# A change to a kernel

A Trainium2 kernel in raw Bass. Each change is traced through the code before it is run; then its result is given, and at the end why.

## The inputs

The reference program's inputs, by name, type and shape:

~~~text
x: float32 [2048, 128]
adj: float32 [2048, 2048]
L0_gnn_W: float32 [128, 128]
L0_gnn_bias: float32 [128]
L0_gnn_b: float32 [1]
L0_ffn_gate_w: float32 [128, 16]
L0_ffn_gate_b: float32 [16]
L0_ffn_w1: float32 [16, 128, 256]
L0_ffn_w2: float32 [16, 128, 256]
L0_ffn_w3: float32 [16, 256, 128]
L1_gnn_W1: float32 [64, 128]
L1_gnn_W2: float32 [64, 64]
L1_gnn_W3: float32 [64, 128]
L1_gnn_U1: float32 [2, 128, 128]
L1_gnn_U2: float32 [2, 128, 128]
L1_gnn_ln_g: float32 [128]
L1_gnn_ln_b: float32 [128]
L1_ffn_Wr: float32 [128, 8]
L1_ffn_br: float32 [8]
L1_ffn_W1: float32 [8, 128, 256]
L1_ffn_b1: float32 [8, 256]
L1_ffn_W2: float32 [8, 256, 128]
L1_ffn_b2: float32 [8, 128]
L1_ffn_gamma: float32 [128]
L1_ffn_beta: float32 [128]
~~~

## The kernel

This version passes the check below. Parts that the changes do not touch are left out, as marked.

~~~python
import math
from contextlib import ExitStack
import concourse.bass as bass
from concourse import mybir
ALU = mybir.AluOpType
ACT = mybir.ActivationFunctionType
F32 = mybir.dt.float32
BF16 = mybir.dt.bfloat16
I32 = mybir.dt.int32
U32 = mybir.dt.uint32
AX_X = mybir.AxisListType.X
P = 128
N = 2048
D = 128
NT = N // P
CH = 512
NC = N // CH
TPC = CH // P
# ... lines 19 to 39 left out
def build(nc, x, adj, L0_gnn_W, L0_gnn_bias, L0_gnn_b, L0_ffn_gate_w, L0_ffn_gate_b, L0_ffn_w1,
# ... lines 41 to 43 left out
    with ExitStack() as ctx:
# ... lines 45 to 49 left out
        big = sb("big", [P, 16384])
        res = sb("res", [P, NT, D])
        xn = sb("xn", [P, NT, D])
        xnT = sb("xnT", [P, N])
# ... lines 54 to 59 left out
        ident = sb("ident", [P, P])
        identb = sb("identb", [P, P], BF16)
        ones = sb("ones", [P, P])
        hacc = sb("hacc", [P, NT, D])
        xa2 = sb("xa2", [P, NT, D])
# ... lines 65 to 67 left out
        bank = ctx.enter_context(nc.psum_tensor("bank", [P, 8, CH], F32))
# ... lines 69 to 87 left out
        def inv_std(ch, ts=slice(0, NT)):
            inv_root(ch, rstd[:, ts], var[:, ts], newt[:, ts])
        def mean_var(ch, ts=slice(0, NT), eps=LN_EPS):
# ... lines 91 to 143 left out
        NB = 4
# ... lines 145 to 595 left out
                def take_xT(m):
                    act.wait_ge(t_done, m + 1)
                    if m >= 2:
                        act.wait_ge(h_done, m - 1)
                    nc.scalar.activation(xsT[:, m % 2, :], bank[:, m % 2, 0:SB], ACT.Copy).then_inc(t_out, 1)
# ... lines 601 to 695 left out
                def turn_x(c):
                    for i in range(TPC):
                        t = c * TPC + i
                        pe.wait_ge(x_done, c * TPC + TPC)
                        mm = nc.tensor.transpose(bank[:, 4 + c % 2, i * P:(i + 1) * P], res[:, t, :], ident[:, :])
                    mm.then_inc(xT_done, 1)
# ... lines 702 to 817 left out
        TOP_P = 0.9
        G = 2
        NG = NT // G
        GW = G * P
        NSEG = (8, 16)
        ROUNDS = (4, 5)
# ... lines 824 to 827 left out
        FIRST = -6.0
# ... lines 829 to 831 left out
        (prob, mk, MT) = carve(2 * G * N, G * N, NT * GW)
        prob = prob.rearrange("p (b s n) -> p b s n", b=2, s=G)
        mk = mk.rearrange("p (s n) -> p s n", s=G)
# ... lines 835 to 838 left out
        ranks = MT[:, 0:N]
        r1s = MT[:, 0:2 * CH].rearrange("p (b n) -> p b n", b=2)
# ... lines 841 to 850 stand in the diff
        cand = sb("cand", [P, 2, G, 64])
        cand1 = cand[:, :, :, :].rearrange("p b s n -> p (b s n)").rearrange("p (s n) -> p s n", s=G)
        top = sb("top", [P, G, 8 * max(ROUNDS)])
        cum = sb("cum", [P, G, 8 * max(ROUNDS)])
        rm8 = sb("rm8", [P, 8])
        negm = sb("negm", [P, 2, G])
        Z = sb("Z", [P, 2, G])
        st = sb("st", [P, 16, G])
        (T_, TB, F_, GE, Q_, FH, V_, SM, LO, HI, THETA, EX, EM, MH, DH) = range(15)
        bt = sb("bt", [P, 13, G])
        (B_R1, B_S1, B_R2, B_S2, B_T2, B_TB, B_TB1, B_TG, B_Y, B_B, B_C, B_U, B_V) = range(13)
        first = sb("first", [P, 1])
# ... lines 863 to 867 left out
        rinv = sb("rinv", [P, NT])
        negb = sb("negb", [P, P], BF16)
        lng = sb("lng", [P, D])
        any4i = sb("any4i", [P, 2 * NG], I32)
        def S(k):
            return st[:, k, :]
        def S1(k, s):
            return st[:, k, s:s + 1]
        def names(prefix, *n):
            return [sem(prefix + "_" + x) for x in n]
        (c_ld, c_ldg, c_wt, c_wt_out, c_xn, c_xT, c_xT_v, c_xT_a, c_kk, c_kk_v, c_kk_a, c_qq, c_qq_v, c_qq_a, c_id,
         c_resb, cch_v) = names(
# ... lines 880 to 899 stand in the diff
# ... lines 900 to 902 left out
        ED, HD = L1_ffn_W1.shape[0], L1_ffn_W1.shape[2]
        HCD = HD // P
# ... lines 905 to 910 left out
        wr, brb = hacc[:, ED + 4, 0:ED], hacc[:, ED + 4, ED:2 * ED]
        r8 = hacc[:, ED + 5, 0:80].rearrange("p (k e) -> p k e", k=10)
        meanb = hacc[:, ED + 6, :]
        hid = prob[:, 0, :, :].rearrange("p s n -> p (s n)").rearrange("p (b u n) -> p b u n", b=2, u=2 * HCD)
# ... lines 915 to 920 left out
        (LG, MX, EX8, RW, LD, M8, SC) = range(7)
# ... lines 922 to 930 stand in the diff
        def chunk_of(ap, c):
            return ap[:, c * CH:(c + 1) * CH]
        def tile_of(ap, t):
            return ap[:, t * P:(t + 1) * P]
        with nc.Block() as block:
# ... lines 936 to 966 left out
            def _(pool):
# ... lines 968 to 981 left out
                def B(k, s):
                    return bt[:, k, s:s + 1]
                def BI(k, s):
# ... lines 985 to 992 stand in the diff
                    nc.gpsimd.tensor_scalar(B(B_TG, s), BI(B_TG, s), 1.0 / SLOPE, None, ALU.mult)
# ... lines 994 to 998 left out
                    nc.gpsimd.tensor_scalar(B(B_V, s), B(B_U, s), ONE, ONE - 9.5 * OCTAVE, ALU.min, ALU.max)
# ... lines 1000 to 1007 stand in the diff
                    nc.gpsimd.tensor_scalar(B(B_C, s), B(B_C, s), -1.0, N + 0.5, ALU.mult, ALU.add)
# ... lines 1009 to 1032 left out
            def _(dve):
# ... lines 1034 to 1036 left out
                def op(ins):
                    ch.mark(ins)
                    return ch.n
# ... lines 1040 to 1045 left out
                def take_xT(n, c):
                    dve.wait_ge(c_xT, n * NC + c + 1)
                    nc.vector.tensor_copy(chunk_of(xnT, c), bank[:, c, :]).then_inc(c_xT_v, 1)
                def take_kk(n, c):
                    dve.wait_ge(c_kk, n * NC + c + 1)
                    nc.vector.tensor_copy(chunk_of(kk, c), bank[:, KB[n][c], :]).then_inc(c_kk_v, 1)
# ... lines 1052 to 1064 left out
                def rest(q):
                    dve.wait_ge(ab_part, 2 * q + 2)
                    nc.vector.tensor_tensor(rows4(r1s[:, q % 2, :]), ab_of(q)[:, :, 1, :], parts[:, 0, q * TPC:(q + 1) * TPC, :],
                                            ALU.subtract
                                            ).then_inc(ab_rest, 1)
                def third(q):
                    dve.wait_ge(ab_mid, q + 1)
                    dve.wait_ge(ab_rest, q + 1)
                    nc.vector.tensor_tensor(flat_parts(2, q), r1s[:, q % 2, :], flat_parts(1, q), ALU.subtract
                                            ).then_inc(ab_fin, 1)
# ... lines 1075 to 1131 left out
                def add_pv(g):
# ... lines 1133 to 1137 left out
                    for s in range(G):
                        nc.vector.scalar_tensor_tensor(
                            out=h[:, g * G + s, :], in0=bank[:, 7, s * P:(s + 1) * P],
# ... lines 1141 to 1147 stand in the diff
                        t = g * G + s
                        nc.vector.scalar_tensor_tensor(out=h[:, t, :], in0=bank[:, 4, s * P:(s + 1) * P],
                                                       scalar=rinv[:, t:t + 1], in1=h[:, t, :], op0=ALU.mult,
                                                       op1=ALU.add).then_inc(rx_added, 1)
# ... lines 1152 to 1161 stand in the diff
                    for s in range(G):
                        op(nc.vector.bn_stats(stats[:, g * G + s, :], h[:, g * G + s, :]))
                def group(n, g):
                    b, gg = g % 2, n * NG + g
# ... lines 1166 to 1178 stand in the diff
                            if s:
# ... lines 1180 to 1185 left out
                                vc = op(nc.vector.max(cg[:, s, 8 * j:8 * j + 8], lowg[:, j * SEG:(j + 1) * SEG]))
# ... lines 1187 to 1198 stand in the diff
                        for s in range(G):
                            since(out_of[s])
                            got[s] = op(nc.vector.max(top[:, s, 8 * r:8 * r + 8], cand2[:, s, :] if n and r else cg[:, s, :]))
                        if r + 1 < ROUNDS[n]:
                            for s in range(G):
                                since(got[s])
# ... lines 1205 to 1210 stand in the diff
                        v = op(nc.vector.tensor_tensor_scan(cum[:, s, 0:R8], ones[:, 0:R8], top[:, s, 0:R8],
# ... lines 1212 to 1216 left out
                    v = op(nc.vector.scalar_tensor_tensor(out=TV, in0=cum[:, :, 0:R8], scalar=4.0, in1=top[:, :, 0:R8],
# ... lines 1218 to 1225 stand in the diff
                        if n and RXG[k] == g:
                            add_rx(k)
                    if n:
# ... lines 1229 to 1243 left out
                        for s in range(G):
# ... lines 1245 to 1247 left out
                            since(f[s])
# ... lines 1249 to 1254 stand in the diff
                    for s in range(G):
# ... lines 1256 to 1261 left out
                    nc.vector.scalar_tensor_tensor(out=fl[:, 0:G], in0=Z[:, b, :], scalar=TOP_P * (1 - SLACK),
                                                   in1=S(SM), op0=ALU.mult, op1=ALU.is_gt).then_inc(flags_up, 1)
                    v = op(nc.vector.tensor_tensor(S(F_), S(SM), S(V_), ALU.subtract))
# ... lines 1265 to 1276 stand in the diff
                            if RXG[k] == g:
                                add_rx(k)
                    dve.wait_ge(flags_sum, gg + 1)
# ... lines 1280 to 1290 left out
                    nc.vector.reciprocal(fsc[:, b, :], S(EM)).then_inc(f_ready, 1)
                row_max(0, 0, 0)
                take_qq(0, 2)
                rest(0)
# ... lines 1295 to 1305 stand in the diff
                dve.wait_ge(c_xT, n * NC + NC)
                nc.vector.tensor_copy(xnT[:, N - CH:N - GW], bank[:, LAST[0], 0:GW]).then_inc(c_xT_v, 1)
                dve.wait_ge(c_kk, n * NC + NC)
                nc.vector.tensor_copy(kk[:, N - CH:N - GW], bank[:, LAST[0], 0:GW]).then_inc(c_kk_v, 1)
# ... lines 1310 to 1315 left out
                    return bank[:, b, :].rearrange("p (t d) -> p t d", t=TPC)
# ... lines 1317 to 1335 stand in the diff
                dve.wait_ge(tq_done, 2 * NG * 4 * G)
# ... lines 1337 to 1361 left out
                dve.wait_ge(d_xT_out, NC + 1)
# ... lines 1363 to 1369 stand in the diff
                dve.wait_ge(d_ex, 1)
# ... lines 1371 to 1377 left out
                nc.vector.tensor_scalar(one[3], r8[:, MX, 0:1], -1.0, None, ALU.mult).then_inc(d_nm, 1)
                dve.wait_ge(d_ex, 2)
                ch.link(nc.vector.reciprocal(one[5], one[4]))
# ... lines 1381 to 1387 stand in the diff
                for k in range(2):
                    nc.vector.tensor_copy(dw1[:, k, :], w1all[:, es[k], :].rearrange("p a h -> p (a h)")
                                          ).then_inc(d_w1, 1)
# ... lines 1391 to 1397 stand in the diff
                for k in range(2):
                    nc.vector.tensor_scalar(dw2s[:, k, :, :].rearrange("p c d -> p (c d)"),
                                            w2all[:, es[k], :].rearrange("p a h -> p (a h)"), one[8 + k], None, ALU.mult
                                            ).then_inc(d_w2, 1)
# ... lines 1402 to 1427 left out
            def _(act):
# ... lines 1429 to 1438 left out
                nc.scalar.activation(wqq[:, :].rearrange("p (r k) -> p r k", r=2),
# ... lines 1440 to 1446 stand in the diff
                def take_qq(n, c):
                    act.wait_ge(c_qq, n * NC + c + 1)
                    nc.scalar.activation(chunk_of(qq, c), bank[:, QB[n][c], :], ACT.Copy).then_inc(c_qq_a, 1)
# ... lines 1450 to 1455 left out
                def exp(n, g, s):
                    b, gg = g % 2, n * NG + g
                    act.wait_ge(nm_ready, gg * G + s + 1)
# ... lines 1459 to 1465 stand in the diff
                    b, gg = g % 2, NG + g
                    act.wait_ge(p_ready, gg * G + s + 1)
                    if k:
                        act.wait_ge(found, 4 * g + (s if g else 2 * s) + 1)
                        t = bt[:, B_T2, s:s + 1]
                    else:
# ... lines 1472 to 1482 stand in the diff
                    act.wait_ge(tq_done, gg * 4 * G + k + 1)
                    if k == 0 and gg:
                        act.wait_ge(pv_done, G * gg)
                    nc.scalar.activation(MT[:, 4 * q:4 * q + 4, s * P:(s + 1) * P],
                                         bank[:, 5 + q % 2, :].rearrange("p (j i) -> p j i", j=4),
                                         ACT.Copy).then_inc(mt_out, 1)
                def take_ab(q):
                    act.wait_ge(ab_done, q + 1)
                    nc.scalar.activation(hacc[:, q * TPC:(q + 1) * TPC, :], ab_of(q)[:, :, 0, :], ACT.Copy
                                         ).then_inc(ab_part, 1)
                    nc.scalar.activation(parts[:, 0, q * TPC:(q + 1) * TPC, :], ab_of(q)[:, :, 1, :], ACT.Copy
                                         ).then_inc(ab_part, 1)
                def second(q):
                    act.wait_ge(ab_rest, q + 1)
                    nc.scalar.activation(parts[:, 1, q * TPC:(q + 1) * TPC, :].rearrange("p t d -> p (t d)"),
# ... lines 1498 to 1509 stand in the diff
                    for s in range(G):
                        nc.scalar.activation(xa2[:, g * G + s, :], bank[:, 7, s * P:(s + 1) * P], ACT.Copy,
                                             scale=fsc[:, g % 2, s:s + 1]).then_inc(xa_out, 1)
# ... lines 1513 to 1515 left out
                second(0)
# ... lines 1517 to 1543 stand in the diff
                nc.scalar.activation(kk[:, N - GW:N], bank[:, LAST[1], 0:GW], ACT.Copy).then_inc(c_kk_a, 1)
                def take_u(p):
                    act.wait_ge(u_done, 2 * p + 2)
                    nc.scalar.activation(xa2[:, p * TPC:(p + 1) * TPC, :],
# ... lines 1548 to 1586 stand in the diff
                                         accum_out=sums4[:, i:i + 1]).then_inc(d_xT_out, 1)
                act.wait_ge(d_nm, 1)
                nc.scalar.activation(r8[:, EX8, :], r8[:, LG, :], ACT.Exp, bias=one[0], accum_out=one[1]
                                     ).then_inc(d_ex, 1)
# ... lines 1591 to 1598 stand in the diff
                        v = c * 2 * HCD + u
                        act.wait_ge(d_h, v + 1)
                        if u == 0 and c >= 2:
                            act.wait_ge(d_y, c - 1)
                        nc.scalar.activation(hid[:, c % 2, u, :], bank[:, v % 4, :], ACT.Gelu,
                                             bias=db1[:, u // HCD, u % HCD:u % HCD + 1]).then_inc(d_hid, 1)
            @block.tensor
            def _(pe):
# ... lines 1607 to 1612 left out
                pe.wait_ge(c_wt_out, 2)
# ... lines 1614 to 1624 stand in the diff
                                     ).then_inc(c_kk, 1)
                def make_qq(n, c):
                    nc.tensor.matmul(bank[:, QB[n][c], :], wqq[:, :], chunk_of(xnT, c), start=True, stop=True
                                     ).then_inc(c_qq, 1)
                def logits(n, g, s, ready=None):
# ... lines 1630 to 1639 left out
                def rx_tile(b, i, t):
                    for jt in range(NT):
                        for k in range(3):
                            mm = nc.tensor.matmul(bank[:, b, i * P:(i + 1) * P], adjT[:, jt, t * P:(t + 1) * P],
                                                  parts[:, k, jt, :], start=(jt == 0 and k == 0),
                                                  stop=(jt == NT - 1 and k == 2))
                    return mm
                def rx_first(u):
# ... lines 1648 to 1664 stand in the diff
                        pe.wait_ge(rx_added, G * g)
                    else:
                        pe.wait_ge(sp_part, 12)
# ... lines 1668 to 1670 left out
                def make_ab(q):
                    if q >= 2:
                        pe.wait_ge(ab_rest, q - 1)
                    b = 4 + 2 * (q % 2)
                    for i in range(TPC):
                        o = (i % 2) * STEPS * D
                        mm = nc.tensor.matmul(bank[:, b + i // 2, o:o + STEPS * D], tile_of(xnT, q * TPC + i),
                                              UT[:, 0:STEPS, :].rearrange("p k d -> p (k d)"), start=True, stop=True)
# ... lines 1679 to 1700 stand in the diff
                def turn_mk(n, g, ks):
                    gg = n * NG + g
# ... lines 1703 to 1713 left out
                def pv(n, g, s):
                    gg = n * NG + g
                    pe.wait_ge(mt_out, gg * 4 * G + 4 * (s + 1))
                    if s == 0:
# ... lines 1718 to 1724 stand in the diff
# ... lines 1725 to 1728 left out
                def flag_sum(gg):
                    pe.wait_ge(flags_up, 2 * (gg + 1))
                    pe.wait_ge(mt_out, gg * 4 * G)
                    if gg == NG:
                        pe.wait_ge(u_act, NC)
                    nc.tensor.matmul(bank[0:1, 5, 0:2 * G], ones[:, 0:1], fl[:, :], start=True, stop=True
                                     ).then_inc(flags_sum, 1)
# ... lines 1736 to 1752 left out
                make_ab(0)
# ... lines 1754 to 1790 stand in the diff
                for i, b in enumerate(LAST):
# ... lines 1792 to 1807 left out
                def u_quad(p):
                    for k in range(2):
# ... lines 1810 to 1819 left out
                        mm.then_inc(u_done, 1)
# ... lines 1821 to 1847 stand in the diff
                    pv(1, g - 1, 0)
# ... lines 1849 to 1854 stand in the diff
                    if g < NG:
                        flag_sum(NG + g)
                for i, (a, e) in enumerate(XS):
                    if i == len(XS) - 1:
                        pe.wait_ge(add_done, NT)
                    for t in range(a, e):
                        pe.wait_ge(d_xn, t + 1)
                        mm = nc.tensor.transpose(bank[:, XB[i], (t - a) * P:(t - a + 1) * P], h[:, t, :], ident[:, :])
                    mm.then_inc(d_xT, 1)
# ... lines 1864 to 1870 stand in the diff
                        if v >= 4:
                            pe.wait_ge(d_hid, v - 3)
# ... lines 1873 to 1903 left out
~~~

## The check

Each version is built for the chip and then run in the instruction-level simulator with its race detector on. The run must end, and the outputs must be finite and agree with the reference within bounds. A version can fail by a data race, a semaphore race, a deadlock, NaN or inf, wrong values, a read of memory that it has not written, or a refusal by the build. The simulator fills memory that was never written with NaN and refuses most reads of bytes that still belong to an earlier tile. The race detector takes semaphore waits and drains, with what follows from them, as order. Queue order serves between TensorE's matmuls and transposes, except in the row-tile case below; on another engine it does not order a compute instruction's write after an earlier compute instruction's read, whatever the distance. It also counts as data races, when nothing orders them, two engines on one PSUM bank and 32-partition quadrant, reads included; two matmuls from different row tiles of one tiling mode into one bank and quadrant; and two Pool instructions in which different Q7 cores both read or both write the same 16 partitions, the cores being counted from each operand's start partition. A wait on an engine's compute instruction covers its earlier compute instructions. Most reads of SBUF or PSUM bytes last written under another tensor's name are refused, padding included.

## Change 1, to the kernel above

~~~diff
--- before.py
+++ after.py
@@ -841,10 +841,13 @@
         MT = MT.rearrange("p (j i) -> p j i", j=NT)
         low = hacc[:, :, :].rearrange("p t d -> p (t d)")
         h = xn
+        w_ = xnT[:, :].rearrange("p (t d) -> p t d", t=NT)
         I8 = mybir.dt.int8
         waste0 = mk[:, 0, :].bitcast(I8).rearrange("p (s k n) -> p s k n", s=G, k=2)
-        waste1 = xnT[:, :].bitcast(I8).rearrange("p (s k n) -> p s k n", s=G, k=2)
         UT = sb("UT", [P, 2 * STEPS, D])
+        waste1 = UT[:, :, :].rearrange("p k d -> p (k d)").bitcast(I8)
+        def tries(g, s, k):
+            return 4 + 8 * (g - 1) + 2 * (2 * k + s) if g else 2 * s + k
         wkk = small
         wqq = sb("wqq", [P, 2 * DA])
         tv = sb("tv", [P, G, 8 * max(ROUNDS)])
@@ -880,20 +883,19 @@
             "c", "ld", "ldg", "wt", "wt_out", "xn", "xT", "xT_v", "xT_a", "kk", "kk_v", "kk_a", "qq", "qq_v", "qq_a",
             "id", "resb", "ch_v")
         (l_done, nm_ready, p_ready, m_ready, f_ready, flags_up, flags_sum, tq_done, mt_out, pv_done, rx_done, rx_added,
-         xa_out, ab_done, ab_rest, ab_part, ab_mid, ab_fin, w_done, sp_done, sp_part, tried, found, u_done, u_act, u_dve,
-         add_done) = names(
+         xa_out, ab_done, ab_rest, ab_part, ab_mid, ab_fin, w_done, sp_done, sp_part, tried, counted, c_ready, found, u_done, u_act,
+         u_dve, add_done) = names(
             "c", "l_done", "nm_ready", "p_ready", "m_ready", "f_ready", "flags_up", "flags_sum", "tq_done", "mt_out",
             "pv_done", "rx_done", "rx_added", "xa_out", "ab_done", "ab_rest", "ab_part", "ab_mid",
             "ab_fin", "w_done", "sp_done", "sp_part",
-            "tried", "found", "u_done", "u_act", "u_dve", "add_done")
+            "tried", "counted", "c_ready", "found", "u_done", "u_act", "u_dve", "add_done")
         KB = ((4, 5, 6, 7), (0, 1, 2, 3))
         QB = ((0, 4, 5, 6), (0, 4, 5, 6))
         LAST = (3, 7)
         UB = (7, 5, 6)
-        WB = ((6, 4), (4, 7))
-        WT = [(0, 1, 2)] + [(2 + g,) for g in range(1, NG)] + [(10, 11), (12, 13), (14, 15)]
-        WU = [4] * NG + [4, 7, 4]
-        RXG = (2, 2, 3, 3, 4, 4, 5, 5)
+        WB = (4, 6)
+        WU = [4, 4, 7, 4, 7, 4, 4, 4]
+        RXG = (4, 4, 5, 5, 6, 6, 7, 7)
         PV_FIRST = [k + 1 < RXG[k] + k % 2 for k in range(NG)]
         def ab_of(q):
             b = 4 + 2 * (q % 2)
@@ -922,9 +924,9 @@
         idx8 = sb("idx8", [P, 8], U32)
         sums4 = r8[:, 8, 2:2 + NC + 1]
         one = [r8[:, 7 + k // 8, k % 8:k % 8 + 1] for k in range(24)]
-        (d_ld, d_ldw, d_xn, d_xT, d_xT_out, d_meanb, d_lg, d_nm, d_ex, d_top, d_e21, d_w1, d_w2, d_h, d_hid, d_y,
-         d_out, d_store) = names("d", "ld", "ldw", "xn", "xT", "xT_out", "meanb", "lg", "nm", "ex", "top",
-                                 "e21", "w1", "w2", "h", "hid", "y", "out", "store")
+        (d_ld, d_ldw, d_xn, d_xT, d_xT_out, d_meanb, d_nm, d_ex, d_w1, d_w2, d_h, d_hid, d_y,
+         d_out, d_store) = names("d", "ld", "ldw", "xn", "xT", "xT_out", "meanb", "nm", "ex",
+                                 "w1", "w2", "h", "hid", "y", "out", "store")
         FIRST_TILES = (NG - 1) * G
         XS = [(0, 4), (4, 8), (8, 12), (12, FIRST_TILES), (FIRST_TILES, NT)]
         XB = (0, 1, 2, 3, 4)
@@ -985,8 +987,12 @@
                     return bt[:, k, s:s + 1].bitcast(I32)
                 def after_first(g, s):
                     b = g % 2
-                    pool.wait_ge(tried, 4 * g + (s if g else 2 * s) + 1)
-                    nc.gpsimd.tensor_scalar(B(B_Y, s), B(B_S1, s), float(N), 0.5 * 2.0 ** FIRST, ALU.add, ALU.mult)
+                    pool.wait_ge(tried, tries(g, s, 0) + (2 if g else 1))
+                    if g:
+                        nc.gpsimd.tensor_scalar(B(B_Y, s), B(B_S1, s), float(N), 0.5 * 2.0 ** FIRST, ALU.add, ALU.mult)
+                    else:
+                        pool.wait_ge(counted, 2 * s + 1)
+                        nc.gpsimd.tensor_scalar(B(B_Y, s), B(B_S1, s), 2.0 ** FIRST, None, ALU.mult)
                     nc.gpsimd.tensor_scalar(B(B_TG, s), Z[:, b, s:s + 1], 1.0 - TOP_P, None, ALU.mult)
                     pool.drain()
                     nc.gpsimd.tensor_tensor(B(B_B, s), B(B_Y, s), B(B_R1, s), ALU.subtract)
@@ -1000,8 +1006,12 @@
                     nc.gpsimd.tensor_scalar(BI(B_T2, s), B(B_U, s), ONE, ONE - 9.5 * OCTAVE, ALU.min, ALU.max
                                             ).then_inc(found, 1)
                 def after_second(g, s):
-                    pool.wait_ge(tried, 4 * g + (s + 3 if g else 2 * s + 2))
-                    nc.gpsimd.tensor_scalar(B(B_C, s), B(B_S2, s), float(N), 0.5, ALU.add, ALU.mult)
+                    pool.wait_ge(tried, tries(g, s, 1) + (2 if g else 1))
+                    if g:
+                        nc.gpsimd.tensor_scalar(B(B_C, s), B(B_S2, s), float(N), 0.5, ALU.add, ALU.mult)
+                    else:
+                        pool.wait_ge(counted, 2 * s + 2)
+                        nc.gpsimd.tensor_scalar(B(B_C, s), B(B_S2, s), 1.0, None, ALU.mult)
                     nc.gpsimd.tensor_tensor(B(B_TG, s), B(B_TG, s), B(B_V, s), ALU.add)
                     pool.drain()
                     nc.gpsimd.tensor_tensor(B(B_Y, s), B(B_C, s), B(B_T2, s), ALU.mult)
@@ -1141,7 +1151,7 @@
                             scalar=fsc[:, g % 2, s:s + 1], in1=h[:, g * G + s, :], op0=ALU.mult, op1=ALU.add
                             ).then_inc(add_done, 1)
                 def add_rx(g):
-                    dve.wait_ge(rx_done, len(WT) + g + 1)
+                    dve.wait_ge(rx_done, NG + g + 1)
                     if PV_FIRST[g]:
                         dve.wait_ge(add_done, G * (g + 1))
                     for s in range(G):
@@ -1152,10 +1162,27 @@
                 def take_w(u):
                     dve.wait_ge(rx_done, u + 1)
                     dve.wait_ge(ab_part, 2 * NC)
-                    for i, t in enumerate(WT[u]):
-                        nc.vector.scalar_tensor_tensor(out=hacc[:, t, :], in0=bank[:, WU[u], i * P:(i + 1) * P],
-                                                       scalar=rinv[:, t:t + 1], in1=hacc[:, t, :],
-                                                       op0=ALU.mult, op1=ALU.add).then_inc(w_done, 1)
+                    if u == 6:
+                        dve.wait_ge(u_act, NC + 1)
+                    if u == 1:
+                        dve.wait_ge(u_done, 2 * NC)
+                        dve.wait_ge(w_done, G)
+                        nc.vector.tensor_copy(w_[:, 0:G, :], hacc[:, 0:G, :]).then_inc(w_done, 1)
+                    for s in range(G):
+                        t = G * u + s
+                        nc.vector.scalar_tensor_tensor(out=(w_ if u else hacc)[:, t, :],
+                                                       in0=bank[:, WU[u], s * P:(s + 1) * P], scalar=rinv[:, t:t + 1],
+                                                       in1=(hacc if u < 6 else w_)[:, t, :], op0=ALU.mult, op1=ALU.add
+                                                       ).then_inc(w_done, 1)
+                def count(s, k):
+                    dve.wait_ge(p_ready, NG * G + s + 1)
+                    if k:
+                        dve.wait_ge(found, 2 * s + 1)
+                    if s or k:
+                        dve.wait_ge(counted, 2 * s + k)
+                    nc.vector.tensor_scalar(mk[:, 1, :], prob[:, 0, s, :], bt[:, B_T2, s:s + 1] if k else first[:, 0:1],
+                                            None, ALU.is_lt, ALU.add, accum_out=bt[:, 2 * k + B_S1, s:s + 1]
+                                            ).then_inc(counted, 1)
                 def stats_of(g):
                     dve.wait_ge(add_done, G * (g + 1))
                     dve.wait_ge(rx_added, G * (g + 1))
@@ -1166,13 +1193,17 @@
                     R8 = 8 * ROUNDS[n]
                     SEG = N // NSEG[n]
                     cg = cand1 if n else cand[:, b, :, :]
-                    dve.wait_ge(p_ready, gg * G + G)
+                    if n:
+                        dve.wait_ge(p_ready, gg * G + G)
+                    else:
+                        dve.wait_ge(c_ready, gg * G + G)
                     lowg = low
                     if n and g == 0:
                         lowg = mk[:, 1, :]
-                        dve.wait_ge(tq_done, gg * 4 * G)
+                        dve.wait_ge(counted, 3)
                     if n and g == 1:
-                        dve.wait_ge(sp_done, 12)
+                        dve.wait_ge(w_done, NT - 2 * G + 1)
+                        dve.wait_ge(u_act, NC + 1)
                     if n:
                         for s in range(G):
                             dve.wait_ge(found, 4 * g + (s + 3 if g else 2 * s + 2))
@@ -1187,12 +1218,12 @@
                             if s == 0 and g + 1 < NG:
                                 row_max(n, g + 1, 1)
                             if g == 0:
-                                take_w(NG + 1 + s)
+                                if s == 0:
+                                    count(1, 1)
+                                take_w(1 + s)
                         op(nc.vector.scalar_tensor_tensor(out=S(FH), in0=Z[:, b, :], scalar=1.0 - TOP_P, in1=S(Q_),
                                                           op0=ALU.mult, op1=ALU.subtract))
-                    else:
-                        op(nc.vector.tensor_scalar(S(FH), Z[:, b, :], -TOP_P, None, ALU.mult))
-                    fh = ch.n
+                        fh = ch.n
                     out_of = [ch.n] * G
                     got = [0] * G
                     for r in range(ROUNDS[n]):
@@ -1205,6 +1236,9 @@
                                 left = cand2[:, s, :] if n else cg[:, s, :]
                                 out_of[s] = op(nc.vector.match_replace(left, top[:, s, 8 * r:8 * r + 8],
                                                                        left if r else cg[:, s, :], -1.0))
+                    if n == 0:
+                        dve.wait_ge(p_ready, gg * G + G)
+                        fh = op(nc.vector.tensor_scalar(S(FH), Z[:, b, :], -TOP_P, None, ALU.mult))
                     since(fh)
                     for s in range(G):
                         since(got[s])
@@ -1218,8 +1252,15 @@
                                                           op0=ALU.mult, op1=ALU.add))
                     since(v)
                     vV = op(nc.vector.tensor_reduce(S(V_), TV, AX_X, ALU.min))
+                    if n == 0 and g == 0:
+                        third(1)
+                        for q in range(2, NC):
+                            rest(q)
+                            third(q)
                     if n == 0 and g + 1 < NG:
-                        row_max(n, g + 1, 1)
+                        row_max(n, g + 1, 0)
+                    if n and g < 2:
+                        take_w(6 if g else 3)
                     since(vV)
                     dve.wait_ge(tq_done, gg * 4 * G)
                     for k in range(0, NG, 2):
@@ -1249,6 +1290,8 @@
                             e[s] = op(nc.vector.match_replace(mk[:, s, N // 2 - 1::-1], eq8[:, 0, s, :],
                                                               prob[:, b, s, N // 2 - 1::-1], 0.0))
                         src = mk
+                        if g == 0:
+                            take_w(4)
                     else:
                         src = prob[:, b, :, :]
                         e = [0] * G
@@ -1265,12 +1308,17 @@
                     since(v)
                     nc.vector.scalar_tensor_tensor(out=fl[:, G:2 * G], in0=Z[:, b, :], scalar=TOP_P * (1 + SLACK),
                                                    in1=S(F_), op0=ALU.mult, op1=ALU.is_le).then_inc(flags_up, 1)
-                    if g + 2 < NG:
+                    if n == 0 and g + 1 < NG:
+                        row_max(n, g + 1, 1)
+                    if n and g + 2 < NG:
                         row_max(n, g + 2, 0)
-                    if n == 0:
-                        if g == 0:
-                            dve.wait_ge(c_id, NT + 1)
-                        take_w(g)
+                    if n == 0 and g == 0:
+                        dve.wait_ge(c_id, NT + 1)
+                        take_w(0)
+                    if n and g == 0:
+                        take_w(5)
+                    if n and g == 1:
+                        take_w(7)
                     if n and g:
                         add_pv(g - 1)
                         for k in range(1, NG, 2):
@@ -1295,11 +1343,6 @@
                 row_max(0, 0, 1)
                 third(0)
                 rest(1)
-                row_max(0, 1, 0)
-                third(1)
-                for q in range(2, NC):
-                    rest(q)
-                    third(q)
                 for g in range(NG):
                     group(0, g)
                 n = 1
@@ -1317,19 +1360,22 @@
                 def xa_quad(p):
                     dve.wait_ge(u_done, 2 * p + 1)
                     nc.vector.tensor_tensor(quad(h, p), quad(h, p), psum_quad(UB[2 * p % 3]), ALU.add).then_inc(u_dve, 1)
+                dve.wait_ge(tq_done, NG * 4 * G)
+                count(0, 0)
+                row_max(n, 0, 1)
                 for p in range(2):
                     xa_quad(p)
-                row_max(n, 0, 1)
+                count(0, 1)
+                count(1, 0)
+                row_max(n, 1, 0)
                 for p in range(2, NC):
                     xa_quad(p)
-                row_max(n, 1, 0)
-                take_w(NG)
                 dve.wait_ge(u_dve, NC)
                 for g in range(NG):
                     group(n, g)
-                    if g >= 2:
-                        stats_of(g - 2)
-                stats_of(NG - 2)
+                    for k in range(NG - 1):
+                        if RXG[k] == g:
+                            stats_of(k)
                 ch.sync()
                 dve.wait_ge(c_ldg, 32)
                 dve.wait_ge(c_resb, NT)
@@ -1363,7 +1409,7 @@
                 ch.link(nc.vector.tensor_reduce(one[15], sums4, AX_X, ALU.add))
                 nc.vector.tensor_scalar(meanb, ones[:, :], one[15], 1.0 / N, ALU.mult, ALU.mult).then_inc(d_meanb, 1)
                 dve.wait_ge(d_ld, 96)
-                dve.wait_ge(d_lg, 1)
+                dve.wait_ge(d_xT, len(XS) + 1)
                 ch.link(nc.vector.tensor_tensor(r8[:, LG, :], bank[:, 0, 8:8 + ED], brb, ALU.add))
                 ch.link(nc.vector.max(r8[:, MX, :], r8[:, LG, :]))
                 nc.vector.tensor_scalar(one[0], r8[:, MX, 0:1], -1.0, None, ALU.mult).then_inc(d_nm, 1)
@@ -1381,7 +1427,7 @@
                 ch.link(nc.vector.tensor_scalar(r8[:, EX8, :], r8[:, EX8, :], one[5], None, ALU.mult))
                 ch.link(nc.vector.max(r8[:, M8, :], r8[:, EX8, :]))
                 v = op(nc.vector.max_index(idx8[:, :], r8[:, M8, :], r8[:, EX8, :]))
-                nc.vector.tensor_tensor(one[6], r8[:, M8, 1:2], r8[:, M8, 0:1], ALU.subtract).then_inc(d_top, 1)
+                nc.vector.tensor_tensor(one[6], r8[:, M8, 1:2], r8[:, M8, 0:1], ALU.subtract).then_inc(d_nm, 1)
                 since(v)
                 dve.wait_ge(d_ldw, 32)
                 es = [bass.ds(dve.value_load(idx8[0:1, k:k + 1], min_val=0, max_val=ED - 1), 1) for k in range(2)]
@@ -1391,7 +1437,7 @@
                 for k in range(2):
                     nc.vector.tensor_copy(db1[:, k, :], b1all[:, es[k], :].rearrange("p a h -> p (a h)")
                                           ).then_inc(d_w1, 1)
-                dve.wait_ge(d_e21, 1)
+                dve.wait_ge(d_ex, 3)
                 ch.link(nc.vector.tensor_scalar(one[8], one[7], 1.0, None, ALU.add))
                 ch.link(nc.vector.reciprocal(one[8], one[8]))
                 ch.link(nc.vector.tensor_tensor(one[9], one[7], one[8], ALU.mult))
@@ -1440,7 +1486,7 @@
                                      bcast(bank[:, 6, 0:DA].unsqueeze(1), [P, 2, DA]), ACT.Copy).then_inc(c_wt_out, 1)
                 def take_xT(n, c):
                     act.wait_ge(c_xT, n * NC + c + 1)
-                    nc.scalar.activation(chunk_of(xnT, c), bank[:, c, :], ACT.Copy).then_inc(c_xT_a, 1)
+                    nc.scalar.activation(chunk_of(xnT, c), bank[:, 4 if n else c, :], ACT.Copy).then_inc(c_xT_a, 1)
                 def take_kk(n, c):
                     act.wait_ge(c_kk, n * NC + c + 1)
                     nc.scalar.activation(chunk_of(kk, c), bank[:, KB[n][c], :], ACT.Copy).then_inc(c_kk_a, 1)
@@ -1459,7 +1505,8 @@
                     if gg >= 2:
                         act.wait_ge(f_ready, gg - 1)
                     if n == 0:
-                        nc.scalar.activation(cand[:, b, s, :], cand[:, b, s, :], ACT.Exp, bias=negm[:, b, s:s + 1])
+                        nc.scalar.activation(cand[:, b, s, :], cand[:, b, s, :], ACT.Exp, bias=negm[:, b, s:s + 1]
+                                             ).then_inc(c_ready, 1)
                     nc.scalar.activation(prob[:, b, s, :], bank[:, 0:4, :].rearrange("p b n -> p (b n)"), ACT.Exp,
                                          bias=negm[:, b, s:s + 1], accum_out=Z[:, b, s:s + 1]).then_inc(p_ready, 1)
                 def below(g, s, k):
@@ -1472,11 +1519,14 @@
                         if g:
                             act.wait_ge(found, 4 * (g - 1) + (s + 3 if g > 1 else 2 * s + 2))
                         t = first[:, 0:1]
-                    waste = waste1 if g else waste0
-                    nc.scalar.activation(waste[:, s, 0, :], prob[:, b, s, :], ACT.Relu, bias=t, scale=-1.0,
-                                         accum_out=bt[:, 2 * k + B_R1, s:s + 1])
-                    nc.scalar.activation(waste[:, s, 1, :], prob[:, b, s, :], ACT.Sign, bias=t, scale=-1.0,
-                                         accum_out=bt[:, 2 * k + B_S1, s:s + 1]).then_inc(tried, 1)
+                    if g:
+                        act.wait_ge(tried, tries(g, s, k))
+                    nc.scalar.activation(waste1 if g else waste0[:, s, k, :], prob[:, b, s, :], ACT.Relu, bias=t, scale=-1.0,
+                                         accum_out=bt[:, 2 * k + B_R1, s:s + 1]).then_inc(tried, 1)
+                    if g:
+                        act.wait_ge(tried, tries(g, s, k) + 1)
+                        nc.scalar.activation(waste1, prob[:, b, s, :], ACT.Sign, bias=t, scale=-1.0,
+                                             accum_out=bt[:, 2 * k + B_S1, s:s + 1]).then_inc(tried, 1)
                 def copy_MT(n, g, k):
                     gg = n * NG + g
                     s, q = divmod(k, 4)
@@ -1498,12 +1548,12 @@
                                          r1s[:, q % 2, :], ACT.Copy).then_inc(ab_mid, 1)
                 def take_part(half, j):
                     if half == 0 and j == 0:
-                        act.wait_ge(rx_done, len(WT))
+                        act.wait_ge(rx_done, NG)
                     for i in range(2):
                         q = 2 * half + i
                         act.wait_ge(sp_done, 6 * half + 2 * j + i + 1)
                         nc.scalar.activation(parts[:, j, q * TPC:(q + 1) * TPC, :].rearrange("p t d -> p (t d)"),
-                                             bank[:, WB[half][i], :], ACT.Copy).then_inc(sp_part, 1)
+                                             bank[:, WB[i], :], ACT.Copy).then_inc(sp_part, 1)
                 def take_pv(g):
                     act.wait_ge(pv_done, G * (g + 1))
                     act.wait_ge(f_ready, g + 1)
@@ -1517,27 +1567,26 @@
                 exp(0, 0, 1)
                 take_ab(2)
                 second(1)
+                take_ab(3)
+                second(2)
+                second(3)
                 for g in range(NG + 1):
-                    if g + 1 < NG:
-                        exp(0, g + 1, 0)
-                    if g == NG:
-                        for c in range(3):
-                            take_xT(1, c)
+                    if g >= 2:
+                        take_pv(g - 2)
                     if g:
                         for k in range(4 * G):
                             copy_MT(0, g - 1, k)
-                            if g == NG and k in (1, 3, 5):
+                            if g == NG - 1 and k in (1, 3):
                                 take_kk(1, k // 2)
-                    if g == NG:
+                    if g < NG and g % 2 and g > 1:
+                        take_xT(1, g // 2 - 1)
+                    if g == NG - 1:
+                        take_kk(1, 2)
                         take_qq(1, 0)
-                    if g == 0:
-                        take_ab(3)
-                        second(2)
-                        second(3)
                     if g + 1 < NG:
+                        exp(0, g + 1, 0)
                         exp(0, g + 1, 1)
-                    if g:
-                        take_pv(g - 1)
+                take_pv(NG - 1)
                 act.wait_ge(c_xT, NC + NC + 1)
                 nc.scalar.activation(xnT[:, N - GW:N], bank[:, LAST[1], 0:GW], ACT.Copy).then_inc(c_xT_a, 1)
                 act.wait_ge(c_kk, NC + NC + 1)
@@ -1548,39 +1597,37 @@
                                          bank[:, UB[(2 * p + 1) % 3], :].rearrange("p (t d) -> p t d", t=TPC), ACT.Copy
                                          ).then_inc(u_act, 1)
                 exp(1, 0, 0)
-                for p in range(2):
-                    take_u(p)
                 act.wait_ge(c_id, NT + 1)
                 below(0, 0, 0)
                 exp(1, 0, 1)
-                for p in range(2, NC):
+                for p in range(2):
                     take_u(p)
                 below(0, 0, 1)
                 below(0, 1, 0)
                 exp(1, 1, 0)
+                for p in range(2, NC):
+                    take_u(p)
                 below(0, 1, 1)
-                below(1, 0, 0)
-                exp(1, 1, 1)
-                take_part(0, 0)
-                below(1, 1, 0)
-                take_part(0, 1)
-                take_part(0, 2)
-                below(1, 0, 1)
-                take_part(1, 0)
-                below(1, 1, 1)
-                take_part(1, 1)
-                take_part(1, 2)
-                for g in range(1, NG + 1):
-                    if g + 1 < NG:
+                act.wait_ge(u_done, 2 * NC)
+                nc.scalar.activation(xnT[:, 3 * CH:], hacc[:, 3 * TPC:, :].rearrange("p t d -> p (t d)"), ACT.Copy
+                                     ).then_inc(u_act, 1)
+                for g in range(NG + 1):
+                    if g and g + 1 < NG:
                         exp(1, g + 1, 0)
-                    for k in range(4 * G):
-                        copy_MT(1, g - 1, k)
+                    if g:
+                        for k in range(4 * G):
+                            copy_MT(1, g - 1, k)
                     if g + 1 < NG:
                         below(g + 1, 0, 0)
                         exp(1, g + 1, 1)
                         below(g + 1, 1, 0)
                         below(g + 1, 0, 1)
+                        if g in (2, 3):
+                            take_part(g - 2, 0)
                         below(g + 1, 1, 1)
+                        if g in (2, 3):
+                            take_part(g - 2, 1)
+                            take_part(g - 2, 2)
                 for i, (a, e) in enumerate(XS):
                     act.wait_ge(d_xT, i + 1)
                     nc.scalar.activation(xnT[:, a * P:e * P], bank[:, XB[i], 0:(e - a) * P], ACT.Copy,
@@ -1591,8 +1638,8 @@
                 act.wait_ge(d_nm, 2)
                 nc.scalar.activation(r8[:, EX8, :], r8[:, RW, :], ACT.Exp, bias=one[3], accum_out=one[4]
                                      ).then_inc(d_ex, 1)
-                act.wait_ge(d_top, 1)
-                nc.scalar.activation(one[7], one[6], ACT.Exp).then_inc(d_e21, 1)
+                act.wait_ge(d_nm, 3)
+                nc.scalar.activation(one[7], one[6], ACT.Exp).then_inc(d_ex, 1)
                 act.wait_ge(d_w1, 4)
                 for c in range(NC):
                     for u in range(2 * HCD):
@@ -1614,11 +1661,17 @@
                 nc.tensor.matmul(bank[:, 6, 0:DA], raw1[0:DA, :], raw2[0:DA, DA:2 * DA], start=True, stop=True
                                  ).then_inc(c_wt, 1)
                 def turn_x(n, c):
+                    if n:
+                        pe.wait_ge(xa_out, (c + 1) * TPC)
+                        pe.wait_ge(w_done, G)
+                        if c:
+                            pe.wait_ge(c_xT_a, 2 + c)
                     for i in range(TPC):
                         t = c * TPC + i
                         if n == 0:
                             pe.wait_ge(c_xn, t + 1)
-                        mm = nc.tensor.transpose(bank[:, c, i * P:(i + 1) * P], (xa2 if n else h)[:, t, :], ident[:, :])
+                        mm = nc.tensor.transpose(bank[:, 4 if n else c, i * P:(i + 1) * P], (xa2 if n else h)[:, t, :],
+                                                 ident[:, :])
                     mm.then_inc(c_xT, 1)
                 def make_kk(n, c):
                     nc.tensor.matmul(bank[:, KB[n][c], :], wkk[:, :], chunk_of(xnT, c), start=True, stop=True
@@ -1648,17 +1701,14 @@
                     if u == 0:
                         pe.wait_ge(c_id, NT + 1)
                         pe.wait_ge(ab_fin, NC)
-                    elif u < NG:
-                        pe.wait_ge(w_done, WT[u][0])
-                    elif u == NG:
-                        pe.wait_ge(w_done, WT[u][0])
+                    elif u == 1:
                         pe.wait_ge(c_qq_v, 2 + 1)
-                    elif u == NG + 1:
+                    elif u == 2:
                         pe.wait_ge(u_dve, NC)
                     else:
-                        pe.wait_ge(w_done, WT[u - 1][0])
-                    for i, t in enumerate(WT[u]):
-                        mm = rx_tile(WU[u], i, t)
+                        pe.wait_ge(w_done, G * (u - 1 if u < 6 else u) + 1)
+                    for s in range(G):
+                        mm = rx_tile(WU[u], s, G * u + s)
                     mm.then_inc(rx_done, 1)
                 def rx(g):
                     if g:
@@ -1679,22 +1729,16 @@
                     mm.then_inc(ab_done, 1)
                 def less_w(half, j):
                     if j == 0:
-                        pe.wait_ge(w_done, NT)
-                        pe.wait_ge(u_act, NC)
-                        pe.wait_ge(u_dve, NC)
-                        if half:
-                            pe.wait_ge(sp_part, 6)
-                        else:
-                            pe.wait_ge(c_id, NT + 1)
+                        pe.wait_ge(w_done, NT + 1)
+                        pe.wait_ge(mt_out, (NG + 2 + half) * 4 * G)
                     for i in range(2):
                         q = 2 * half + i
                         if j:
                             pe.wait_ge(sp_part, 6 * half + 2 * (j - 1) + i + 1)
-                        mm = nc.tensor.matmul(bank[:, WB[half][i], :], ident[:, :],
-                                              hacc[:, q * TPC:(q + 1) * TPC, :].rearrange("p t d -> p (t d)"), start=True,
-                                              stop=(j == 0))
+                        mm = nc.tensor.matmul(bank[:, WB[i], :], ident[:, :],
+                                              xnT[:, q * CH:(q + 1) * CH], start=True, stop=(j == 0))
                         for k in range(j):
-                            mm = nc.tensor.matmul(bank[:, WB[half][i], :], negb[:, :],
+                            mm = nc.tensor.matmul(bank[:, WB[i], :], negb[:, :],
                                                   parts[:, k, q * TPC:(q + 1) * TPC, :].rearrange("p t d -> p (t d)"),
                                                   start=False, stop=(k == j - 1))
                         mm.then_inc(sp_done, 1)
@@ -1718,7 +1762,7 @@
                         if n == 0 and g:
                             pe.wait_ge(xa_out, G * g)
                         if n and g == 0:
-                            pe.wait_ge(sp_part, 12)
+                            pe.wait_ge(w_done, G * 5 + 1)
                         if n and g:
                             pe.wait_ge(add_done, G * g)
                     src = xa2 if n else h
@@ -1754,37 +1798,35 @@
                 make_ab(1)
                 logits(0, 0, 1)
                 make_ab(2)
+                make_ab(3)
                 logits(0, 1, 0)
-                make_ab(3)
-                for g in range(NG):
-                    if g:
-                        turn_mk(0, g - 1, range(2))
-                        rx_first(g)
+                rx_first(0)
+                logits(0, 1, 1)
+                flag_sum(0)
+                for g in range(1, NG):
+                    turn_mk(0, g - 1, range(2))
+                    if g + 1 < NG:
+                        logits(0, g + 1, 0)
+                    else:
+                        pe.wait_ge(p_ready, NG * G)
+                        make_kk(1, 0)
+                    turn_mk(0, g - 1, range(2, 4))
+                    if g == NG - 1:
+                        make_kk(1, 1)
+                    turn_mk(0, g - 1, range(4, 8))
+                    if g % 2 and g > 1:
+                        turn_x(1, g // 2 - 1)
+                    pv(0, g - 1, 0)
                     if g + 1 < NG:
                         logits(0, g + 1, 1)
-                    if g == 0:
-                        rx_first(0)
-                    if g:
-                        turn_mk(0, g - 1, range(2, 8))
-                    if g == NG - 1:
-                        pe.wait_ge(p_ready, NG * G)
-                        for c in range(3):
-                            pe.wait_ge(xa_out, (c + 1) * TPC)
-                            turn_x(1, c)
-                    if g:
-                        pv(0, g - 1, 0)
-                    if g + 2 < NG:
-                        logits(0, g + 2, 0)
+                    else:
+                        pe.wait_ge(c_xT_a, 2 + 3)
+                        make_kk(1, 2)
+                        pe.wait_ge(c_kk_a, 2 + 1)
+                        make_qq(1, 0)
                     flag_sum(g)
-                    if g:
-                        pv(0, g - 1, 1)
-                turn_mk(0, NG - 1, range(2))
-                for c in range(3):
-                    pe.wait_ge(c_xT_a, 2 + c + 1)
-                    make_kk(1, c)
-                    turn_mk(0, NG - 1, range(2 * c + 2, 2 * c + 4))
-                pe.wait_ge(c_kk_a, 2 + 1)
-                make_qq(1, 0)
+                    pv(0, g - 1, 1)
+                turn_mk(0, NG - 1, range(8))
                 for s in range(G):
                     pv(0, NG - 1, s)
                 pe.wait_ge(xa_out, NT)
@@ -1821,27 +1863,29 @@
                 logits(1, 0, 0, ready1)
                 for c in range(2, NC):
                     make_qq(1, c)
+                logits(1, 0, 1)
                 for p in range(2):
                     u_quad(p)
-                logits(1, 0, 1)
+                logits(1, 1, 0)
                 for p in range(2, NC):
                     u_quad(p)
-                logits(1, 1, 0)
-                rx_first(NG)
-                rx_first(NG + 1)
+                rx_first(1)
                 logits(1, 1, 1)
-                rx_first(NG + 2)
-                for j in range(3):
-                    less_w(0, j)
+                rx_first(2)
+                rx_first(3)
+                rx_first(4)
                 logits(1, 2, 0)
-                for j in range(3):
-                    less_w(1, j)
+                rx_first(5)
                 flag_sum(NG)
                 for g in range(1, NG + 1):
+                    if g in (3, 4):
+                        pe.wait_ge(sp_part, 6 * (g - 2))
                     turn_mk(1, g - 1, range(2))
                     if g + 1 < NG:
                         logits(1, g + 1, 1)
                     turn_mk(1, g - 1, range(2, 8))
+                    if g == 1:
+                        rx_first(6)
                     for k in range(0, NG, 2):
                         if RXG[k] == g:
                             rx(k)
@@ -1849,6 +1893,11 @@
                     if g + 2 < NG:
                         logits(1, g + 2, 0)
                     pv(1, g - 1, 1)
+                    if g == 1:
+                        rx_first(7)
+                    if g in (2, 3):
+                        for j in range(3):
+                            less_w(g - 2, j)
                     for k in range(1, NG, 2):
                         if RXG[k] == g:
                             rx(k)
@@ -1864,7 +1913,7 @@
                 pe.wait_ge(d_xT_out, NC + 1)
                 pe.wait_ge(d_ld, 96)
                 pe.wait_ge(d_meanb, 1)
-                nc.tensor.matmul(bank[:, 0, 8:8 + ED], meanb, wr, start=True, stop=True).then_inc(d_lg, 1)
+                nc.tensor.matmul(bank[:, 0, 8:8 + ED], meanb, wr, start=True, stop=True).then_inc(d_xT, 1)
                 def up(c):
                     for u in range(2 * HCD):
                         v = c * 2 * HCD + u
~~~

### Trace

1. The diff in order.
- `waste1` moves from `xnT` to `UT` as int8. `w_` is a tile view of `xnT`. `tries` numbers the `tried` increments.
- `counted` and `c_ready` appear. `d_lg`, `d_top` and `d_e21` fold into `d_xT`, `d_nm` and `d_ex`. `WB`, `WU` and `RXG` change, and `WT` goes.
- Pool takes direct counts for g=0.
- `take_w` goes two tiles at a time, u=1..7 into `xnT`. `count` writes `mk[:,1,:]` and bt. Group 0 prefers `c_ready`. `row_max`, `rest`, `third` and `stats_of` move.
- ACT: `take_pv` comes one trip later, `take_xT(1,c)` reads bank 4, `below` is chained by `tried`, and `hacc` tiles 12-15 are copied to `xnT`.
- PE: `turn_x(1,c)` uses bank 4, with new places for `rx_first`, `less_w` and `make_kk`.

2. Shapes. `make_ab` fits two tiles of `STEPS*D` in a 512-column bank, and `ab_of(q)` indexes 0 and 1, so STEPS=2. `UT` is 4*128 fp32 = 2048 bytes, so `waste1` is [128, 2048] int8 and matches `prob[:, b, s, :]`. `waste0[:, s, k, :]` gives four 2048-byte pieces in the 8192 bytes of `mk[:,0,:]`. No new tensor is allocated. Two semaphores come and three go.

3. Does `below` overwrite `UT` while `u_quad` may read it? ACT has `act.wait_ge(u_done, 2 * NC)` before any `below(1, ..)`. Within `UT`, Relu waits `tries(g,s,k)` and Sign waits that plus 1. For g=1, ACT order (0,0),(1,0),(0,1),(1,1) gives 4,6,8,10; for g=2 it starts at 12. These match the increments, and g=0 gives 0..3. Write after write is closed.

4. Pool values. `tensor_scalar(... ALU.is_lt, ALU.add, accum_out=...)` counts p < t. The old (Sign sum + N)/2 is the same count, so `2.0 ** FIRST` and 1.0 are the right factors. Slot `2 * k + B_S1` is 1 or 3, namely B_S1 and B_S2. ACT rewrites them in `below(1, s, 0)` only after found 2s+2, which follows Pool's reads.

5. Cycle among `count`, `found` and `tried`? `count(0,0)` gives counted 1, and with tried 1 Pool gives found 1. `count(0,1)` waits 1 and gives 2. `count(1,0)` gives 3, and Pool with tried 3 gives found 3. `count(1,1)`, issued in trip s=0 of group(1,0), needs found 3 and gives 4. Trip s=1 needs found 4, which Pool gives after counted 4. No cycle.

6. Does `count(1, 1)` write `mk[:,1,:]` over unfinished maxima of trip s=0? Its own waits do not name them. Between stands `row_max(1,1,1)`, whose body is left out. It reduces into `rm8` and produces `negm` from it; that read of fresh bytes needs a completion wait on a later DVE instruction, which covers the earlier maxima. Nothing printed shows a fault, but this is the thinnest point.

7. `w_done`: `take_w(0)` gives 2; the copy in `take_w(1)` gives 3, then 5; u gives 2u+3, ending 17. `rx_first(3)` on bank 4 waits 5, (4) on bank 7 waits 7, (5) waits 9, (6) waits 13, (7) waits 15. Each names the previous reader of its bank. `pv(1,0,0)` on bank 7 waits 11, past `take_w(4)`. `less_w` waits 17. Bank 4 for (1) is covered by `c_qq_v` 3, and bank 7 for (2) by `u_dve` 4.

8. Reuse of `xnT`. The first DVE write there waits `u_done` 8, after all PE reads of xnT by queue order. Tiles 12-15 come from ACT with u_act 5, awaited at u==6. `low` in `hacc` for group(1,1) waits `w_done` 13 and u_act 5: takes 0..5 and the ACT copy are then past. Takes 6 and 7 read `w_`. Closed.

9. Layer 0 loop. At PE g=3, `turn_x(1,0)` needs xa_out 4; ACT g=3 begins with `take_pv(1)`, giving 4. For g=7, `take_pv(5)` gives 12. `turn_x(1,1)` needs c_xT_a 3, left by take_xT(1,0). `make_kk(1,1)` reads chunk 1 with no direct wait, yet `p_ready` 16 was awaited, and `exp(0,7,1)` follows `take_xT(1,1)` on ACT. Covered.

10. `fsc[:, b, :]` is rewritten at the end of group(0,g), while the later `take_pv(g-2)` reads it. DVE waits flags_sum g+1; PE issues that after `pv(0,g-1,0)`, which waits xa_out 2(g-1). Ordered. The matching `pv` in bank 7 has that wait too.

11. Start of layer 0. `second(2)` and `second(3)` precede exp(0,1,0) on ACT and need rest(2), rest(3), now in group(0,0). Up to there that group needs c_ready 2 and p_ready 2, already issued, and ab_part and ab_mid counts that ACT gives ahead of the `second` in question. `third(q)` waits for `rest(q)`, which covers `third(q-1)`, so `rest(q+1)` may reuse its r1s slot. `rx_first(0)` waits ab_fin 4, before logits(0,1,1); row_max(0,1,1) comes after flags. No cycle.

12. Group(1,0) and (1,1). PE offers rx_first(3) after take_w(1), (4) after take_w(2), then logits(1,2,0), then (5) after take_w(3). DVE takes 3, 4, then 5 after row_max(1,2,0). In g=1, (6) stands before pv(1,0,0) and (7) after pv(1,0,1), both before flag_sum(9). DVE takes both before its flags_sum wait. Closed.

13. Splitting. `less_w(0, ..)` at g=2 waits mt_out 80, the last MT copy of group 1, freeing bank 6. `turn_mk` at g=3 waits sp_part 6, at g=4 waits 12. ACT `take_part(0,0)` follows `below(3,0,1)`, fed by Pool and by row_max(1,3,1), which is early in group(1,2). rx_done 8 protects parts. `PV_FIRST` is false for k=6 and 7, matching add_rx(6) before add_pv(6).

14. Tail: d_xT reaches 6, d_nm 1,2,3 and d_ex 1,2,3, each from one engine. `stats_of(6)` at g=7 finds 14 additions of each kind.

15. Forecast: no fault was reached. The riskiest access is `count(1, 1)` into `mk[:,1,:]`, closed by the completion wait inside `row_max`; after it, `take_w` into `xnT`, closed by `dve.wait_ge(u_done, 2 * NC)`. A race would be the likeliest failure if step 6 did not hold.

Verdict before the run: it passes the check (chance of passing: 77 in 100).

### Result

The version passed the check. It also gave the right result on a Trainium2 chip.

## Why change 1 passed

A near version failed with a data race:

~~~text
RaceCondition: Single-core race (core 0)
WRITE(big) without proper synchronization with prior op WRITE(big) which is DVE instruction #1087, but this WRITE is only synchronized with DVE instructions through #1084.
Prior Instruction I-6887 : DVE TensorScalarPtr wait:S[c_found]>=1 out=[dt.float32@big_set+10240:[[16384, 128], [1, 2048]], dt.float32@bt_set+6:[[26, 128], [1, 1]]] in=[dt.float32@big_set:[[16384, 128], [1, 2048]], dt.float32@bt_set+8:[[26, 128], [1, 1]]] op0=AluOpType.is_lt reverse0=False op1=AluOpType.add reverse1=False apply_transpose=False is_tensor_scalar_addr=False is_scalar_tensor_tensor=False is_tensor_tensor_scan=False negate_second_output=False  update:S[c_counted]++1
[cut]
~~~

From that version to this one (the hunks that bear on the fault; 7 others are left out):

~~~diff
--- before.py
+++ after.py
@@ -1169,9 +1173,12 @@
                         nc.vector.scalar_tensor_tensor(out=(w_ if u else hacc)[:, t, :],
                                                        in0=bank[:, WU[u], s * P:(s + 1) * P], scalar=rinv[:, t:t + 1],
-                                                       in1=hacc[:, t, :], op0=ALU.mult, op1=ALU.add).then_inc(w_done, 1)
+                                                       in1=(hacc if u < 6 else w_)[:, t, :], op0=ALU.mult, op1=ALU.add
+                                                       ).then_inc(w_done, 1)
                 def count(s, k):
                     dve.wait_ge(p_ready, NG * G + s + 1)
                     if k:
                         dve.wait_ge(found, 2 * s + 1)
+                    if s or k:
+                        dve.wait_ge(counted, 2 * s + k)
                     nc.vector.tensor_scalar(mk[:, 1, :], prob[:, 0, s, :], bt[:, B_T2, s:s + 1] if k else first[:, 0:1],
                                             None, ALU.is_lt, ALU.add, accum_out=bt[:, 2 * k + B_S1, s:s + 1]
~~~

It most easily breaks where `count(0, 1)` and `count(1, 0)` stand back to back on DVE. Both dump their comparison output into `mk[:, 1, :]`, and only the accumulators differ. The line that keeps it right is `dve.wait_ge(counted, 2 * s + k)` under `if s or k:`. For `count(1, 0)` it waits for 2, the completion of `count(0, 1)`.

The near version lacked that wait. Its message names the prior write: a `TensorScalarPtr` waiting for `c_found` at 1, writing `big` at +10240 and `bt` at +6 (B_S2 = 3, s = 0), and incrementing `c_counted`. That is `count(0, 1)`, DVE #1087. The second writer is not printed. It is likely `count(1, 0)`, which waited only for `p_ready`, and the message says it was ordered with DVE only through #1084.

`count(0, 1)` was already safe after `count(0, 0)`: it waits for found 1, which Pool gives only after counted 1. `count(1, 1)` is covered likewise by found 3, which follows counted 3. So of the three waits, the one for 2 closes the reported race.

The rule comes from the message and the check: DVE queue order does not order two overlapping writes here; a wait or an explicit drain must. The diff between the two versions has other edits too, and no run isolates this line.

The trace in hindsight. The forecast was right. Step 4 is loose in two places, neither of which opens a fault. `(Sign sum + N)/2` counts an element equal to the threshold as one half, while `is_lt` counts it as zero, so the two counts agree only without ties. And `below(1, s, 0)` rewrites only B_R1 and B_S1; B_S2 is rewritten by `below(1, s, 1)`, which waits for a still later `found`. The real risk was only partly reached. Step 5 followed the `counted` values for a cycle, but left out that `count(1, 0)` waits for 2, and never asked about `count(0, 1)` and `count(1, 0)` writing the same bytes. Steps 6 and 15 put the risk at `count(1, 1)` over the maxima and closed it with a wait inside `row_max`; that body is left out, so this is a guess. The simulator pass settles that doubt for the checker, not its reason. Recounted and correct: `tries` 4, 6, 8, 10, then 12; `w_done` 17; `mt_out` 80; `d_xT` 6.

To carry over. When a change adds consecutive DVE instructions that share a throwaway output, check each pair for a completion wait, even if only the accumulators are used; note which pairs a cross-engine wait already covers.
